# Moving the fp16 high/low split of the expert weights from the attention phase into the expert tile loop, with a two-slot staging buffer

A Trainium2 kernel in raw Bass, reviewed for correctness before it was run.

## The reference

~~~python
import numpy as np
import jax
import jax.numpy as jnp
def _softmax(x, axis=-1):
    return jax.nn.softmax(x, axis=axis)
def _gelu(x):
    return jax.nn.gelu(x, approximate=True)
def _silu(x):
    return jax.nn.silu(x)
def _sigmoid(x):
    return jax.nn.sigmoid(x)
def _layernorm(x, axis=-1, eps=1e-05):
    m = jnp.mean(x, axis=axis, keepdims=True)
    v = jnp.var(x, axis=axis, keepdims=True)
    return (x - m) / jnp.sqrt(v + eps)
def _scatter_add(tgt, idx, src, axis=0):
    return tgt.at[idx].add(src)
def _segment_sum(src, seg, n):
    return jax.ops.segment_sum(src, seg, n)
kernel_name = 'mk_xattn_ffn_d1_seqx_r4_f4103c'
def setup_inputs(seed: int=0):
    np.random.seed(seed)
    _w = jnp.asarray
    def _rec_inputs():
        import jax
        import jax.numpy as jnp
        _rk = jax.random.key(seed)
        x = -7.109e-05 + 0.9999 * jax.random.normal(jax.random.fold_in(_rk, 1), (4, 512, 512), jnp.float32)
        _lenS = 512 - jax.random.randint(jax.random.fold_in(_rk, 7), (4,), 0, max(1, 512 // 4) + 1, jnp.int32)
        _lenS2 = 512 - jax.random.randint(jax.random.fold_in(_rk, 8), (4,), 0, max(1, 512 // 4) + 1, jnp.int32)
        _ctx_512P = jax.random.normal(jax.random.fold_in(_rk, 11), (4, 16, 128), jnp.float32)
        _ctx_512c = jax.random.dirichlet(jax.random.fold_in(_rk, 511), 0.3 * jnp.ones((16,), jnp.float32), (4, 512))
        _ctx_512t = jnp.einsum('bsk,bkd->bsd', _ctx_512c, _ctx_512P)
        _ctx_512t = _ctx_512t * jax.lax.rsqrt(jnp.mean(jnp.square(_ctx_512t)) + 1e-12) * 0.953939
        ctx_512 = 2.81802e-05 + 1.00001 * (_ctx_512t + 0.3 * jax.random.normal(jax.random.fold_in(_rk, 611), (4, 512, 128), jnp.float32))
        return (x, ctx_512)
    x, ctx_512 = _rec_inputs()
    def _L0_xattn_setup():
        import jax, jax.numpy as jnp
        import numpy as np
        EPS = 1e-06
        IMAGE_DIMS = 512
        key = jax.random.key(seed)
        k1, k2, k3 = jax.random.split(key, 3)
        B, I, J, D = (16, 512, 512, 128)
        p = jax.random.normal(k1, (B, I, J), dtype=jnp.float32)
        k_v = jax.random.normal(k2, (B, J, D), dtype=jnp.float32)
        W_k = jax.random.normal(k3, (D, D), dtype=jnp.float32) * (1.0 / np.sqrt(D))
        b_k = jnp.zeros((D,), dtype=jnp.float32)
        ln_gamma = jnp.ones((J,), dtype=jnp.float32)
        ln_beta = jnp.zeros((J,), dtype=jnp.float32)
        return {'p': p, 'k_v': k_v, 'W_k': W_k, 'b_k': b_k, 'ln_gamma': ln_gamma, 'ln_beta': ln_beta}
    _L0_xattn_all = _L0_xattn_setup()
    _L0_xattn_in = {k: v for k, v in _L0_xattn_all.items() if k in ('W_k', 'b_k', 'ln_gamma', 'ln_beta')}
    del _L0_xattn_all
    def _L0_ffn_setup():
        import jax, jax.numpy as jnp
        import numpy as np
        TOP_K = 2
        key = jax.random.key(seed)
        ks = jax.random.split(key, 5)
        B, T, D, E, H = (4, 512, 512, 8, 352)
        s = 1.0 / np.sqrt(D)
        sh = 1.0 / np.sqrt(H)
        return {'x': jax.random.normal(ks[0], (B, T, D), dtype=jnp.float32), 'Wg': jax.random.normal(ks[1], (E, D), dtype=jnp.float32) * s, 'W1': jax.random.normal(ks[2], (E, H, D), dtype=jnp.float32) * s, 'W2': jax.random.normal(ks[3], (E, H, D), dtype=jnp.float32) * s, 'W3': jax.random.normal(ks[4], (E, D, H), dtype=jnp.float32) * sh}
    _L0_ffn_all = _L0_ffn_setup()
    _L0_ffn_in = {k: v for k, v in _L0_ffn_all.items() if k in ('Wg', 'W1', 'W2', 'W3')}
    del _L0_ffn_all
    return {'x': x, 'ctx_512': ctx_512, 'L0_xattn_W_k': _L0_xattn_in['W_k'], 'L0_xattn_b_k': _L0_xattn_in['b_k'], 'L0_xattn_ln_gamma': _L0_xattn_in['ln_gamma'], 'L0_xattn_ln_beta': _L0_xattn_in['ln_beta'], 'L0_ffn_Wg': _L0_ffn_in['Wg'], 'L0_ffn_W1': _L0_ffn_in['W1'], 'L0_ffn_W2': _L0_ffn_in['W2'], 'L0_ffn_W3': _L0_ffn_in['W3']}
def reference(x, ctx_512, L0_xattn_W_k, L0_xattn_b_k, L0_xattn_ln_gamma, L0_xattn_ln_beta, L0_ffn_Wg, L0_ffn_W1, L0_ffn_W2, L0_ffn_W3):
    import jax
    import jax.numpy as jnp
    def _L0_xattn_ref(p, k_v, W_k, b_k, ln_gamma, ln_beta):
        import jax, jax.numpy as jnp
        import numpy as np
        EPS = 1e-06
        IMAGE_DIMS = 512
        kv = k_v @ W_k.T + b_k
        out = jnp.einsum('bij,bjd->bid', p, kv)
        scale = IMAGE_DIMS ** (-0.5)
        sim = jnp.einsum('bid,bjd->bij', out, kv) * scale
        mu = jnp.mean(sim, axis=-1, keepdims=True)
        var = jnp.var(sim, axis=-1, keepdims=True)
        sim = (sim - mu) * jax.lax.rsqrt(var + EPS) * ln_gamma + ln_beta
        attn = jax.nn.softmax(sim, axis=-1)
        return attn
    def _L0_ffn_ref(x, Wg, W1, W2, W3):
        import jax, jax.numpy as jnp
        import numpy as np
        TOP_K = 2
        E = Wg.shape[0]
        scores = jnp.einsum('btd,ed->bte', x, Wg)
        topk_s, topk_i = jax.lax.top_k(scores, TOP_K)
        probs = jax.nn.softmax(topk_s, axis=-1)
        onehot = (topk_i[..., None] == jnp.arange(E)).astype(x.dtype)
        w = jnp.einsum('btk,btke->bte', probs, onehot)
        y = jnp.zeros_like(x)
        for e in range(E):
            h = jax.nn.silu(jnp.einsum('btd,hd->bth', x, W1[e])) * jnp.einsum('btd,hd->bth', x, W2[e])
            y = y + w[..., e:e + 1] * jnp.einsum('bth,dh->btd', h, W3[e])
        return y
    x = x + _L0_xattn_ref(_layernorm(x, axis=-1), ctx_512, L0_xattn_W_k, L0_xattn_b_k, L0_xattn_ln_gamma, L0_xattn_ln_beta)
    x = x + _L0_ffn_ref(_layernorm(x, axis=-1), L0_ffn_Wg, L0_ffn_W1, L0_ffn_W2, L0_ffn_W3)
    return x
_drawn_inputs = setup_inputs
def setup_inputs(seed=0):
    import zlib
    import numpy as np
    out = dict(_drawn_inputs(seed))
    spreads = {'L0_xattn_b_k': (0.0, 2.0),
     'L0_xattn_ln_gamma': (1.0, 0.6),
     'L0_xattn_ln_beta': (0.0, 2.0)}
    factors = {'ctx_512': 2.93, 'L0_xattn_W_k': 5.095}
    for name, (base, spread) in spreads.items():
        noise = np.random.default_rng([zlib.crc32(name.encode()), seed]).standard_normal(out[name].shape)
        drawn = base * np.exp(spread * noise) if base else spread * noise
        out[name] = jnp.asarray(drawn.astype(out[name].dtype))
    for name, factor in factors.items():
        out[name] = (out[name] * factor).astype(out[name].dtype)
    return out
~~~

## The kernel before

This version passed the check below.

Parts that the change does not touch are left out, as marked.

~~~python
from contextlib import ExitStack
import numpy as np
import concourse.bass as bass
from concourse import mybir
ALU = mybir.AluOpType
ACT = mybir.ActivationFunctionType
F32, F16, BF16, I32, U32 = mybir.dt.float32, mybir.dt.float16, mybir.dt.bfloat16, mybir.dt.int32, mybir.dt.uint32
AX = mybir.AxisListType
P = 128
B, N, D = 4, 512, 512
C = 128
E, H = 8, 352
T = B * N
TPB = N // P
G = T // P
DC = D // P
HCH = [(0, 128), (128, 128), (256, 96)]
HC = len(HCH)
TOPK = 2
NT = (TOPK * T + E * (P - 1)) // P
NQ = NT + 1
ROW = D + 4
XEPS, SEPS = 1e-5, 1e-6
NTHR = T // P
W12N, W3N = DC * 2 * H, HC * D
WH = W12N // 2
WARM_GATHER = 10
NSCALE = 2.0 ** 10
WSCALE = 2.0 ** 15
def wait(eng, sem, value):
    if isinstance(value, int) and value <= 0:
        return
    eng.wait_ge(sem, value)
def build(nc, x, xT, ctxT, wkT, bk, gamma, beta, wgT, w12, w3a, w3b, out):
    ctx = ExitStack()
    with ctx:
        def sb(name, shape, dt=F32):
            return ctx.enter_context(nc.sbuf_tensor(name, shape, dt))
        def sem(name):
            return ctx.enter_context(nc.semaphore(name))
        bank = [ctx.enter_context(nc.psum_tensor(f"bank{i}", [P, 512], F32)) for i in range(8)]
        n_table = nc.dram_tensor("n_table", [T, ROW], F32, kind="Internal").ap()
        SCRATCH = DC * N + T
        W12 = sb("W12", [P, E * W12N + SCRATCH])
        parts = W12[:, 0:E * W12N].bitcast(F16)
        scratch = W12[:, E * W12N:E * W12N + SCRATCH]
        W3 = sb("W3", [P, E * W3N])
        xT_s = scratch[:, 0:DC * N]
        ctx_s = scratch[:, DC * N:SCRATCH]
        wk_s = sb("wk_s", [P, C])
        bk_s = sb("bk_s", [P, 1])
        wg_s = sb("wg_s", [P, DC, E])
        gam_s = sb("gam_s", [P, N])
        beta_s = sb("beta_s", [P, N])
        x_s = sb("x_s", [P, TPB, D])
# ... lines 56 to 66 left out
        ident = sb("ident", [P, P])
        below = sb("below", [P, P], F16)
        ones16 = sb("ones16", [P, P], F16)
        iota = sb("iota", [P, P])
        thr = sb("thr", [P, NTHR])
        tok1 = sb("tok1", [P, G])
# ... lines 73 to 75 left out
        eps_x = sb("eps_x", [P, 1])
        spare_v = sb("spare_v", [1, 16])
        spare_a = sb("spare_a", [P, 2])
        spare_p = sb("spare_p", [1, 16])
        ones = sb("ones", [P, P])
        guard = sb("guard", [P, 2])
        wjunk_a = sb("wjunk_a", [P, WH], BF16)
        wjunk_v = sb("wjunk_v", [P, WH], BF16)
        wsq = sb("wsq", [P, 4])
        wsum = sb("wsum", [P, 2])
        wrs = sb("wrs", [P, 2])
        wsc = sb("wsc", [P, 2])
        wrec = sb("wrec", [P, 2])
        winv = sb("winv", [P, E])
        invt = sb("invt", [P, NQ])
        zero8 = sb("zero8", [P, E])
        ksum = sb("ksum", [P, 1])
        kneg = sb("kneg", [P, 1])
# ... lines 94 to 127 left out
        rf = sb("rf", [P, G * TOPK])
        tfree = sb("tfree", [P, 2 * NQ])
        gidx = sb("gidx", [P, NQ], U32)
        sidx = sb("sidx", [P, NQ], U32)
        gcol = sb("gcol", [P, 2], U32)
        scol = sb("scol", [P, 2], U32)
        ecol = sb("ecol", [P, NQ])
        ecoli = sb("ecoli", [P, NQ], I32)
        oh_r = xT_s[:, 0:G * TOPK * P // 2].bitcast(F16).rearrange("p (c r) -> p c r", r=P)
        oh_q = ctx_s[:, 0:G * TOPK * NQ // 2].bitcast(F16).rearrange("p (c q) -> p c q", q=NQ)
        cmp_t = ctx_s[:, 1024:1024 + NQ * E].rearrange("p (t e) -> p t e", e=E)
        zrow = prod_s
        x_flat = x_s[:, :, :].rearrange("p a n -> p (a n)")
        ng = [x_flat[:, k * ROW:(k + 1) * ROW] for k in range(2)]
        nTm = [v[:, :].bitcast(F16) for v in (kvg_s, kv_s)]
        act_a = [L_s[:, k, 0:H] for k in range(2)]
        hid = [x1_s[:, k, 0:H] for k in range(2)]
# ... lines 145 to 181 left out
        NCONST = 15
# ... lines 183 to 216 left out
        FIRST, PAIRS = 3, (NT - 2 - 3) // 2
        def expert_tiles(eng, body):
# ... lines 219 to 223 left out
            for t in range(FIRST + 2 * PAIRS, NT + 1):
                body(t // 2, t % 2)
        def exists(t):
            return not isinstance(t, int) or 0 <= t < NT
        block = ctx.enter_context(nc.Block())
        @block.sync
        def _(eng):
            xrows = x.rearrange("(g p) d -> g p d", p=P)
            orows = out[0:T, :].rearrange("(g p) d -> g p d", p=P)
            nrows = n_table.rearrange("(g p) d -> g p d", p=P)
            for dst, src in ((wk_s[:, :], wkT), (ctx_s[:, 0:N], ctxT[:, 0:N]), (bk_s[:, :], bk)):
                eng.dma_start(dst, src).then_inc(s_key, 16)
            eng.dma_start(xT_s, xT[0]).then_inc(s_xT, 16)
            for dst, src in ((gam_s[:, :], gamma.to_broadcast([P, N])), (beta_s[:, :], beta.to_broadcast([P, N]))):
                eng.dma_start(dst, src).then_inc(s_gam, 16)
            for i in range(TPB):
                eng.dma_start(x_s[:, i, :], xrows[i]).then_inc(s_xl[i], 16)
            for dst, src in ((wg_s[:, :, :], wgT), (ctx_s[:, N:T], ctxT[:, N:T])):
                eng.dma_start(dst, src).then_inc(s_cin, 16)
            w3v = W3[:, :].rearrange("p (c d) -> p c d", d=D)
            def load_w12(e, s_w, before):
                wait(eng, s_w, 16 * before)
                eng.dma_start(W12[:, bass.ds((e + 1) * W12N, W12N)], w12[bass.ds(e, 1)].rearrange("a p n -> (a p) n")).then_inc(s_w, 16)
            def load_w3(e):
                wait(eng, s_w3, 32 * e)
                one = bass.ds(e, 1)
                eng.dma_start(w3v[:, bass.ds(e * HC, 2), :], w3a[one].rearrange("a p c d -> (a p) c d")).then_inc(s_w3, 16)
                eng.dma_start(w3v[0:HCH[2][1], bass.ds(e * HC + 2, 1), :].rearrange("p c d -> p (c d)"),
                              w3b[one].rearrange("a p d -> (a p) d")).then_inc(s_w3, 16)
            def weights(b, q):
                if q == 1 and real(b + 1):
                    load_w12(2 * b + 2, s_we, b + 1)
                if q == 2 and real(b):
                    load_w3(b)
                if q == 3 and real(b + 1):
                    eng.wait_ge(s_op, b + 2)
                    load_w12(2 * b + 3, s_wo, b + 1)
            load_w12(0, s_we, 0)
            load_w12(1, s_wo, 0)
            def slot(b, i):
                if i == TPB - 1 and real(b + 2) and not (isinstance(b, int) and b < -1):
                    eng.wait_ge(s_op, b + 2)
                    eng.dma_start(xT_s, xT[bass.ds(b + 2, 1)].rearrange("a p n -> p (a n)")).then_inc(s_xT, 16)
                b1, i1 = lag(b, i, 1)
                if real(b1):
                    g = g_of(b1, i1)
                    eng.wait_ge(s_x1, g + 1)
                    eng.dma_start(orows[bass.ds(g, 1)].rearrange("a p d -> (a p) d"), x1_s[:, i1 % 2, :]).then_inc(s_stx[i1 % 2], 16)
                    if real(b1 + 1):
                        eng.dma_start(x_s[:, i1, :], xrows[bass.ds(g + TPB, 1)].rearrange("a p d -> (a p) d")).then_inc(s_xl[i1], 16)
                    eng.wait_ge(s_n, g + 1)
                    eng.dma_start(nrows[bass.ds(g, 1), :, 0:D].rearrange("a p d -> (a p) d"), n_s[:, i1 % 2, :]).then_inc(s_stn[i1 % 2], 16)
            def router_store(b):
                if isinstance(b, int) and b == 0:
# ... lines 278 to 280 left out
                eng.dma_start(nrows[bass.ds((b - 1) * TPB, TPB), :, D:ROW].rearrange("g p k -> p g k"),
                              wrow[:, bass.ds((b - 1) * TPB, TPB), :]).then_inc(s_wst, 16)
            batches(eng, slot, router_store, weights)
            eng.wait_ge(s_zr, 1)
# ... lines 285 to 289 left out
        def _(eng):
# ... lines 291 to 304 left out
            for dst, step, n, first, mul in ((iota, 1, P, 0, 0), (thr, P, NTHR, 0, 0), (tok1, P, G, 1, 1), (dump1, 0, 1, T + 1, 1)):
                eng.iota(dst[:, :], [[step, n]], base=first, channel_multiplier=mul,
                         allow_small_or_imprecise_dtypes=True).then_inc(s_const, 1)
            def scale(b, i):
                g, k = g_of(b, i), i % 2
                eng.wait_ge(s_va, g + 1)
                wait(eng, s_T, g - 1)
                eng.tensor_tensor(alpha[:, k:k + 1], va[:, k:k + 1], half[:, :], ALU.pow).then_inc(s_al, 1)
            def norm(b, i):
                g, k = g_of(b, i), i % 2
                eng.wait_ge(s_sq, g + 1)
                eng.tensor_tensor(vd[:, k:k + 1], ssq[:, k:k + 1], inv_d[:, :], ALU.mult).then_inc(s_vd, 1)
                eng.wait_ge(s_vd, g + 1)
                eng.tensor_tensor(vr[:, k:k + 1], vd[:, k:k + 1], eps_x[:, :], ALU.add).then_inc(s_vr, 1)
                eng.wait_ge(s_vr, g + 1)
                wait(eng, s_n, g - 1)
                eng.tensor_tensor(rstd[:, k:k + 1], vr[:, k:k + 1], half[:, :], ALU.pow).then_inc(s_rs, 1)
                hold(eng, 0, (s_rs, g + 1), (s_stn[k], 16 * (b * TPB // 2 + i // 2)), (s_nTp, g - 1))
                eng.tensor_scalar(n_s[:, k, :], x1_s[:, k, :], xneg[:, k:k + 1], rstd[:, k:k + 1], ALU.add, ALU.mult).then_inc(s_n, 1)
            def gamma_keys(b):
                eng.wait_ge(s_kvc, b + 1)
                wait(eng, s_ngam, 2 if isinstance(b, int) else 0)
                wait(eng, s_S, TPB * b)
                eng.tensor_tensor(kvg_s[:, :], kv_s[:, :], gam_s[:, :], ALU.mult).then_inc(s_kvg, 1)
            def slot(b, i):
                bn_, in_ = lead(b, i)
                if real(bn_):
                    scale(bn_, in_)
                if i == 2 and real(b):
                    eng.wait_ge(s_wsum, 2 * b + 2)
                    wait(eng, s_winv, 2 * b)
                    eng.tensor_tensor(wrs[:, :], wsum[:, :], half[:, 0:1].to_broadcast([P, 2]), ALU.pow).then_inc(s_wrs, 1)
                b1, i1 = lag(b, i, 1)
                if real(b1):
# ... lines 339 to 347 left out
            eng.tensor_tensor(oh_q.rearrange("p (g k) q -> p g (k q)", k=TOPK), oh_q.rearrange("p (g k) q -> p g (k q)", k=TOPK),
                              tok1[:, :, None].to_broadcast([P, G, TOPK * NQ]), ALU.mult).then_inc(s_rq, 1)
            eng.wait_ge(s_idx, 1)
            for i in range(2):
# ... lines 352 to 355 left out
            def gather(j, r):
# ... lines 357 to 361 left out
                wait(eng, s_wm, t - 1)
                eng.tensor_copy(gcol[:, r:r + 1], gidx[:, bass.ds(t, 1)]).then_inc(s_gc, 1)
                hold(eng, 1, (s_gc, t + 1))
                eng.indirect_dma_start(out=ng[r], out_offset=None, in_=n_table,
                                       in_offset=bass.IndirectOffsetOnAxis(ap=gcol[:, r:r + 1], axis=0)).then_inc(s_ng[r], 16)
            def body(j, r):
                gather(j + 1, r)
                t = 2 * j + r - 1
                if exists(t):
                    eng.tensor_copy(scol[:, 1 - r:2 - r], sidx[:, bass.ds(t, 1)]).then_inc(s_scc, 1)
                    hold(eng, 2, (s_scc, t + 1), (s_y, t + 1), (s_sct, 16 * t))
                    eng.indirect_dma_start(out=out, out_offset=bass.IndirectOffsetOnAxis(ap=scol[:, 1 - r:2 - r], axis=0),
                                           in_=ym[1 - r], in_offset=None, compute_op=ALU.add).then_inc(s_sct, 16)
            gather(0, 0)
            gather(0, 1)
# ... lines 377 to 379 left out
        def _(eng):
# ... lines 381 to 387 left out
            def kvj_evac(b):
                eng.wait_ge(s_kvjp, b + 1)
                wait(eng, s_op, b)
                eng.activation(kvj_s[:, :, :].rearrange("p a n -> p (a n)"), bank[1][:, :], ACT.Copy).then_inc(s_kvj, 1)
            def o_evac(b):
                eng.wait_ge(s_op, b + 1)
                wait(eng, s_S, TPB * b)
                wait(eng, s_prod, b)
                eng.activation(oT_s[:, :], bank[1][:, :], ACT.Copy).then_inc(s_o, 1)
            def scaled(b, i):
                g, k = g_of(b, i), i % 2
                eng.wait_ge(s_S, g + 1)
                eng.wait_ge(s_al, g + 1)
                wait(eng, s_x1, g - 1)
                eng.activation(L_s[:, k, :], bank[2 + i][:, :], ACT.Copy, scale=alpha[:, k:k + 1]).then_inc(s_T, 1)
            def slot(b, i):
                b3, i3 = lag(b, i, 3)
                if real(b3):
                    g = g_of(b3, i3)
                    eng.wait_ge(s_nTp, g + 1)
                    eng.wait_ge(s_scp, g + 1)
                    eng.activation(nT_s[:, i3 % 2, :], bank[6][:, :], ACT.Copy).then_inc(s_nT, 1)
                if real(b):
                    g, k = g_of(b, i), i % 2
# ... lines 412 to 419 left out
                if real(b1):
# ... lines 421 to 423 left out
                    wait(eng, s_sq, g)
                    eng.activation(junk[:, :], x1_s[:, k, :], ACT.Square, bias=xneg[:, k:k + 1],
                                   accum_out=ssq[:, k:k + 1]).then_inc(s_sq, 1)
                if i == 2 and real(b + 1):
# ... lines 428 to 430 left out
                if i == 0 and real(b + 1):
                    kvj_evac(b + 1)
                if real(b3) and i3 == 3:
                    eng.wait_ge(s_dl, b3 + 1)
                    cols = bass.ds(b3 * TPB, TPB)
                    eng.activation(edl[:, cols], dlt[:, cols], ACT.Exp).then_inc(s_ed, 1)
            def high_part(e, h, batch, k):
                eng.wait_ge(s_wsc, batch + 1)
                if h == 0:
                    wait(eng, s_lo, 2 * e - 1)
                eng.activation(parts[:, bass.ds(e * 2 * W12N + h * WH, WH)], W12[:, bass.ds((e + 1) * W12N + h * WH, WH)], ACT.Copy,
                               scale=wsc[:, k:k + 1]).then_inc(s_hi, 1)
            def weights(b, q):
                if q == 0 and real(b - 1):
                    high_part(2 * b - 2, 1, b - 1, 0)
                if (q == 1 or q == 2) and real(b - 1):
                    high_part(2 * b - 1, q - 1, b - 1, 1)
                if q < 2 and real(b):
                    eng.wait_ge(s_we, 16 * (b + 1))
                    wait(eng, s_wqp, b)
                    wait(eng, s_wqa, 2 * b + q)
                    eng.activation(wjunk_a[:, :], W12[:, bass.ds((2 * b + 1) * W12N + q * WH, WH)], ACT.Square,
                                   accum_out=wsq[:, q:q + 1]).then_inc(s_wqa, 1)
                if q == 3 and real(b):
                    high_part(2 * b, 0, b, 0)
            eng.wait_ge(s_key, 16 * 3)
            kv_evac(0)
            kvj_evac(0)
            o_evac(0)
            batches(eng, slot, None, weights)
            eng.activation(spare_a[:, 1:2], half[:, :], ACT.Silu)
            def mT_evac(j, r):
                t = 2 * j + r
                if exists(t):
                    eng.wait_ge(s_mTp, t + 1)
                    wait(eng, s_bp, t - 1)
                    eng.activation(nTm[r][:, 0:D], bank[5][:, :], ACT.Copy, scale=NSCALE).then_inc(s_mT, 1)
            def tile(j, r):
                t = 2 * j + r
                if exists(t):
                    eng.wait_ge(s_ap, t + 1)
                    wait(eng, s_h, t - 1)
                    eng.activation(act_a[r], bank[r][:, 0:H], ACT.Silu, scale=invt[:, bass.ds(t, 1)]).then_inc(s_a, 1)
                if exists(t - 1):
                    eng.wait_ge(s_hTp, t)
                    wait(eng, s_yp, t - 2)
                    for c, (_, n) in enumerate(HCH):
                        if c == 0:
                            eng.activation(hT[1 - r][:, 0:2, :].rearrange("p c m -> p (c m)"), bank[6][:, 0:2 * P], ACT.Copy).then_inc(s_hT, 1)
                        if c == 2:
                            eng.activation(hT[1 - r][0:n, 2, :], bank[6][0:n, 2 * P:3 * P], ACT.Copy).then_inc(s_hT, 1)
                mT_evac(j + (1 if r else 0), 1 - r)
                if exists(t - 1):
                    eng.wait_ge(s_yp, t)
                    eng.wait_ge(s_wm, t)
                    wait(eng, s_sct, 16 * (t - 2))
                    eng.activation(ym[1 - r], bank[4 if r else 7][:, :], ACT.Copy, scale=wm[:, 1 - r:2 - r]).then_inc(s_y, 1)
            mT_evac(0, 0)
            eng.wait_ge(s_wx, 1)
            expert_tiles(eng, tile)
        @block.vector
        def _(eng):
            def centre_keys(b):
                eng.wait_ge(s_kv, b + 1)
                eng.tensor_scalar(kneg[:, :], ksum[:, :], -1.0 / N, None, ALU.mult).then_inc(s_kneg, 1)
                eng.wait_ge(s_kneg, b + 1)
                eng.tensor_scalar(kv_s[:, :], kv_s[:, :], kneg[:, 0:1], None, ALU.add).then_inc(s_kvc, 1)
            def gram_copy(b):
                eng.wait_ge(s_Gp, b + 1)
                wait(eng, s_ogp, b)
                eng.tensor_scalar(G_s[:, :], bank[0][:, 0:C], 1.0 / N, None, ALU.mult).then_inc(s_G, 1)
            def square_in(b):
                eng.wait_ge(s_ogp, b + 1)
                eng.wait_ge(s_o, b + 1)
                wait(eng, s_mp, b)
                eng.tensor_tensor(prod_s[:, :], bank[0][:, :], oT_s[:, :], ALU.mult).then_inc(s_prod, 1)
            def mean_square(b):
                eng.wait_ge(s_mp, b + 1)
                eng.tensor_scalar(msq[:, :], bank[1][:, 0:TPB], N * SEPS * XEPS, None, ALU.add).then_inc(s_msq, 1)
            def x_stats(b, i):
                g, k = g_of(b, i), i % 2
# ... lines 512 to 515 left out
            def scale_in(b, i):
# ... lines 517 to 519 left out
                wait(eng, s_al, g - 1)
                eng.tensor_scalar(va[:, k:k + 1], mv[:, k, 1:2], N * SEPS, msq[:, i:i + 1], ALU.mult, ALU.add).then_inc(s_va, 1)
            def router(b):
                cols = bass.ds(b * TPB, TPB)
                eng.wait_ge(s_ti, TPB * (b + 1) + 1)
                eng.tensor_tensor(dlt[:, cols], top[:, :, 1],
                                  top[:, :, 0], ALU.subtract).then_inc(s_dl, 1)
                eng.tensor_copy(wrow[:, cols, 2:4], topi[:, :, 0:2]).then_inc(s_wi, 1)
            def router_weights(b):
                cols = bass.ds(b * TPB, TPB)
                eng.wait_ge(s_ed, b + 1)
                eng.tensor_scalar(wden[:, cols], edl[:, cols], 1.0, None, ALU.add).then_inc(s_wd, 1)
                eng.wait_ge(s_wd, b + 1)
                w1 = wrow[:, cols, 0:1].rearrange("p g a -> p (g a)")
                w2 = wrow[:, cols, 1:2].rearrange("p g a -> p (g a)")
                eng.reciprocal(w1, wden[:, cols]).then_inc(s_w1, 1)
                eng.wait_ge(s_w1, b + 1)
                eng.tensor_tensor(w2, edl[:, cols], w1, ALU.mult).then_inc(s_w2, 1)
            def weight_sums(b):
                eng.wait_ge(s_wqp, b + 1)
                wait(eng, s_wrs, b)
                eng.tensor_reduce(wsum[:, :], bank[7][:, E:E + 4].rearrange("p (k h) -> p k h", h=2), AX.X, ALU.add).then_inc(s_wsum, 1)
                eng.wait_ge(s_wsum, 2 * b + 1)
                eng.tensor_tensor(wsum[:, :], wsum[:, :], guard[:, :], ALU.max).then_inc(s_wsum, 1)
            def weight_scale(b):
                eng.wait_ge(s_wrs, b + 1)
                wait(eng, s_lo, 4 * b)
                eng.tensor_scalar(wsc[:, :], wrs[:, :], WSCALE, None, ALU.mult).then_inc(s_wsc, 1)
                eng.reciprocal(wrec[:, :], wrs[:, :]).then_inc(s_winv, 1)
                eng.wait_ge(s_winv, 2 * b + 1)
                eng.tensor_scalar(winv[:, bass.ds(2 * b, 2)], wrec[:, :], 1.0 / (WSCALE * NSCALE), None, ALU.mult).then_inc(s_winv, 1)
            def low_part(e, h, k):
                eng.wait_ge(s_hi, 2 * e + h + 1)
                if k == 1:
                    wait(eng, s_lo, 2 * e)
                high = parts[:, bass.ds(e * 2 * W12N + h * WH, WH)]
                eng.scalar_tensor_tensor(parts[:, bass.ds(e * 2 * W12N + W12N + h * WH, WH)], W12[:, bass.ds((e + 1) * W12N + h * WH, WH)],
                                         wsc[:, k:k + 1], high, ALU.mult, ALU.subtract).then_inc(s_lo, 1)
            def weights(b, q):
                if real(b - 1):
                    if q < 2:
                        low_part(2 * b - 2, q, 0)
                    else:
                        low_part(2 * b - 1, q - 2, 1)
                if q < 2 and real(b):
                    eng.wait_ge(s_wo, 16 * (b + 1))
                    wait(eng, s_wqp, b)
                    first = isinstance(b, int) and b == 0
                    for h in ([[], [0, 1]][q] if first else [q]):
                        half_w = W12[:, bass.ds((2 * b + 2) * W12N + h * WH, WH)]
                        wait(eng, s_wqv, 2 * b + h)
                        eng.scalar_tensor_tensor(wjunk_v[:, :], half_w, 1.0, half_w, ALU.mult, ALU.mult,
                                                 accum_out=wsq[:, 2 + h:3 + h]).then_inc(s_wqv, 1)
                if q == 3 and real(b):
                    weight_scale(b)
            def slot(b, i):
                if i == 3 and real(b + 1):
                    square_in(b + 1)
# ... lines 578 to 588 left out
                if real(b1):
# ... lines 590 to 598 left out
                    eng.wait_ge(s_x1, g + 1)
                    eng.tensor_scalar(xneg[:, k:k + 1], xsum[:, k:k + 1], -1.0 / D, None, ALU.mult).then_inc(s_xn, 1)
                if i == TPB - 1 and real(bn_):
                    mean_square(bn_)
# ... lines 603 to 629 left out
            eng.wait_ge(s_gam, 16 * 2)
            eng.tensor_scalar(gam_s[:, :], gam_s[:, :], -1.0, None, ALU.mult).then_inc(s_ngam, 1)
            eng.tensor_scalar(beta_s[:, :], beta_s[:, :], -1.0, None, ALU.mult).then_inc(s_ngam, 1)
            gram_copy(0)
            batches(eng, slot)
            steps = [0]
            def then(ins):
                steps[0] += 1
                ins.then_inc(s_r, 1)
                eng.wait_ge(s_r, steps[0])
            eng.wait_ge(s_const, NCONST)
            eng.wait_ge(s_wi, B)
            eng.wait_ge(s_lo, 2 * E)
            eng.tensor_tensor(oh[:, :, :, :], wrow[:, :, 2:4, None].to_broadcast([P, G, TOPK, E]),
                              iota[:, None, None, 0:E].to_broadcast([P, G, TOPK, E]), ALU.is_equal).then_inc(s_oh, 1)
            router_weights(B - 1)
            eng.wait_ge(s_cntp, 1)
            then(eng.tensor_reduce(cnt[:, :], bank[1][:, 0:G * TOPK * E].rearrange("p (c e) -> p e c", e=E), AX.X, ALU.add))
            then(eng.tensor_tensor(cmp_n[:, :, :], cnt[:, :, None].to_broadcast([P, E, NTHR]),
                                   thr[:, None, :].to_broadcast([P, E, NTHR]), ALU.is_gt))
            then(eng.tensor_reduce(ntile[:, :], cmp_n[:, :, :], AX.X, ALU.add))
            then(eng.tensor_tensor_scan(tend[:, :], ntile[:, :], zero8[:, :], 0.0, ALU.add, ALU.add))
            then(eng.tensor_tensor(start[:, :], tend[:, :], ntile[:, :], ALU.subtract))
            then(eng.tensor_scalar(start[:, :], start[:, :], float(P), None, ALU.mult))
            then(eng.tensor_tensor(base[:, :, :], bank[0][:, 0:G * E].rearrange("p (g e) -> p g e", e=E),
                                   start[:, None, :].to_broadcast([P, G, E]), ALU.add))
            then(eng.tensor_tensor(pick[:, :, :].rearrange("p (g k) e -> p g k e", k=TOPK), oh[:, :, :, :],
                                   base[:, :, None, :].to_broadcast([P, G, TOPK, E]), ALU.mult))
            then(eng.tensor_reduce(pos[:, :], pick[:, :, :], AX.X, ALU.add))
# ... lines 659 to 664 left out
            steps[0] += 1
            then(eng.tensor_copy(rf[:, :], ri[:, :]))
            eng.tensor_tensor(oh_q, qf[:, :, None].to_broadcast([P, G * TOPK, NQ]),
                              iota[:, None, 0:NQ].to_broadcast([P, G * TOPK, NQ]), ALU.is_equal).then_inc(s_ohq, 1)
            for h in range(2):
                cols = slice(h * G * TOPK // 2, (h + 1) * G * TOPK // 2)
                eng.tensor_tensor(oh_r[:, cols, :], rf[:, cols, None].to_broadcast([P, G * TOPK // 2, P]),
                                  iota[:, None, :].to_broadcast([P, G * TOPK // 2, P]), ALU.is_equal).then_inc(s_ohr, 1)
            eng.wait_ge(s_tab, 1)
            eng.tensor_scalar(gidx[:, :], bank[2][:, 0:NQ], -1.0, 0.0, ALU.add, ALU.max).then_inc(s_idx, 1)
            then(eng.tensor_tensor(cmp_t, iota[:, 0:NQ, None].to_broadcast([P, NQ, E]),
                                   tend[:, None, :].to_broadcast([P, NQ, E]), ALU.is_ge))
            then(eng.tensor_reduce(ecol[:, :], cmp_t, AX.X, ALU.add))
            then(eng.tensor_scalar(ecol[:, :], ecol[:, :], float(E - 1), None, ALU.min))
            eng.tensor_copy(ecoli[:, :], ecol[:, :]).then_inc(s_et, 1)
            then(eng.tensor_scalar(tfree[:, 0:NQ], bank[2][:, 0:NQ], 0.0, dump1[:, 0:1], ALU.is_equal, ALU.mult))
            eng.scalar_tensor_tensor(sidx[:, :], bank[2][:, 0:NQ], -1.0, tfree[:, 0:NQ], ALU.add, ALU.add).then_inc(s_idx, 1)
            then(eng.tensor_tensor(cmp_t, ecol[:, :, None].to_broadcast([P, NQ, E]),
                                   iota[:, None, 0:E].to_broadcast([P, NQ, E]), ALU.is_equal))
            then(eng.tensor_tensor(cmp_t, cmp_t, winv[:, None, :].to_broadcast([P, NQ, E]), ALU.mult))
            eng.tensor_reduce(invt[:, :], cmp_t, AX.X, ALU.add).then_inc(s_wx, 1)
            def low_rows(j, r):
                t = 2 * j + r
                if not exists(t):
                    return
                eng.wait_ge(s_mT, t + 1)
                eng.scalar_tensor_tensor(nTm[r][:, D:2 * D], bank[5][:, :], NSCALE, nTm[r][:, 0:D], ALU.mult,
                                         ALU.subtract).then_inc(s_ml, 1)
            def tile(j, r):
                t = 2 * j + r
                if not exists(t):
                    return
                eng.wait_ge(s_ng[r], 16 * (j + 1))
                wait(eng, s_wm, t)
                eng.tensor_scalar(wsel[:, :], ng[r][:, D + 2:D + 4], ecol[:, bass.ds(t, 1)], None, ALU.is_equal).then_inc(s_ws, 1)
                hold(eng, 7, (s_ws, t + 1), (s_y, t - 1))
                eng.tensor_tensor_reduce(wmul[:, :], wsel[:, :], ng[r][:, D:D + 2], 1.0, 0.0, ALU.mult, ALU.add,
                                         wm[:, r:r + 1]).then_inc(s_wm, 1)
                eng.wait_ge(s_a, t + 1)
                eng.wait_ge(s_bp, t + 1)
                wait(eng, s_hTp, t - 1)
                eng.scalar_tensor_tensor(hid[r], bank[2 + r][:, 0:H], invt[:, bass.ds(t, 1)], act_a[r], ALU.mult, ALU.mult).then_inc(s_h, 1)
                low_rows(j + (1 if r else 0), 1 - r)
            low_rows(0, 0)
            expert_tiles(eng, tile)
        @block.tensor
        def _(eng):
            def warm(moving, times):
                for _ in range(times):
                    eng.matmul(bank[7][:, 0:moving.shape[-1]], ones16[:, :], moving, start=True, stop=True)
            def keys(b):
                wait(eng, s_prod, b)
                eng.matmul(bank[0][:, :], wk_s[:, :], ctx_s[:, bass.ds(b * N, N)], start=True, stop=True).then_inc(s_kvp, 1)
            def turn_keys(b):
                eng.wait_ge(s_kvc, b + 1)
# ... lines 720 to 729 left out
            def outs(b):
                eng.wait_ge(s_xT, 16 * (b + 1))
                eng.wait_ge(s_kvj, b + 1)
                for c in range(DC):
                    mm = eng.matmul(bank[1][:, :], kvj_s[:, c, :], xT_s[:, c * N:(c + 1) * N], start=(c == 0), stop=(c == DC - 1))
                mm.then_inc(s_op, 1)
            def gram_outs(b):
                eng.wait_ge(s_G, b + 1)
# ... lines 738 to 810 left out
            for s in range(1, G):
                for k in range(TOPK):
                    eng.matmul(bank[0][:, s * E:G * E], ones16[:, :], oh[:, 0:G - s, k, :], start=False,
                               stop=False, skip_group_check=True)
            eng.matmul(bank[0][:, 0:G * E], below[:, :], oh[:, :, 1, :], start=False, stop=True)
            eng.matmul(bank[1][:, 0:G * TOPK * E], ones16[:, :], oh[:, :, :, :].rearrange("p g k e -> p (g k e)"),
                       start=True, stop=True).then_inc(s_cntp, 1)
            eng.wait_ge(s_rq, 1)
            for c in range(G * TOPK):
                if c % G == 0:
                    eng.wait_ge(s_ohr, c // G + 1)
                mm = eng.matmul(bank[2][:, 0:NQ], oh_r[:, c, :], oh_q[:, c, :], start=(c == 0), stop=(c == G * TOPK - 1))
            mm.then_inc(s_tab, 1)
            warm(oh_r[:, 0:4, :].rearrange("p c r -> p (c r)"), WARM_GATHER)
            def turn_rows(j, r):
                if not exists(2 * j + r):
                    return
                t = 2 * j + r
                eng.wait_ge(s_ng[r], 16 * (j + 1))
                wait(eng, s_mT, t)
                wait(eng, s_ml, t)
                for c in range(DC):
                    mm = eng.transpose(bank[5][:, c * P:(c + 1) * P], ng[r][:, c * P:(c + 1) * P], ident[:, :])
                mm.then_inc(s_mTp, 1)
            def up(e, which, r):
                for c in range(DC):
                    n_high, n_low = [nTm[r][:, k * D + c * P:k * D + (c + 1) * P] for k in range(2)]
                    w_high, w_low = [parts[:, bass.ds((2 * e + k) * W12N + (2 * c + which) * H, H)] for k in range(2)]
                    for k, (n_, w_) in enumerate(((n_high, w_high), (n_high, w_low), (n_low, w_high))):
                        mm = eng.matmul(bank[2 * which + r][:, 0:H], n_, w_, start=(c == 0 and k == 0),
                                        stop=(c == DC - 1 and k == 2))
                return mm
            def tile(j, r):
                t = 2 * j + r
                if exists(t):
                    e = eng.value_load(ecoli[0:1, bass.ds(t, 1)], min_val=0, max_val=E - 1)
                    eng.wait_ge(s_ml, t + 1)
                    wait(eng, s_a, t - 1)
                    up(e, 0, r).then_inc(s_ap, 1)
                if exists(t - 1):
                    eng.wait_ge(s_h, t)
                    wait(eng, s_hT, 2 * (t - 1))
                    for c, (h0, n) in enumerate(HCH):
                        mm = eng.transpose(bank[6][0:n, c * P:(c + 1) * P], hid[1 - r][:, h0:h0 + n], ident[:, :])
                    mm.then_inc(s_hTp, 1)
                if exists(t):
                    wait(eng, s_h, t - 1)
                    up(e, 1, r).then_inc(s_bp, 1)
                turn_rows(j + (1 if r else 0), 1 - r)
                if exists(t - 1):
                    e = eng.value_load(ecoli[0:1, bass.ds(t - 1, 1)], min_val=0, max_val=E - 1)
                    eng.wait_ge(s_w3, 32 * e + 32)
                    eng.wait_ge(s_hT, 2 * t)
                    wait(eng, s_y, t - 2)
                    for c, (h0, n) in enumerate(HCH):
                        mm = eng.matmul(bank[4 if r else 7][:, :], hT[1 - r][0:n, c, :],
                                        W3[0:n, bass.ds(e * W3N + c * D, D)], start=(c == 0), stop=(c == HC - 1))
                    mm.then_inc(s_yp, 1)
            eng.wait_ge(s_et, 1)
            eng.wait_ge(s_lo, 2 * E)
            turn_rows(0, 0)
            expert_tiles(eng, tile)
def kernel(x, ctx_512, L0_xattn_W_k, L0_xattn_b_k, L0_xattn_ln_gamma, L0_xattn_ln_beta, L0_ffn_Wg, L0_ffn_W1, L0_ffn_W2, L0_ffn_W3):
    import concourse.bacc as bacc
    from concourse.bass_utils import run_bass_kernel_spmd
    def chunks(a):
        return np.ascontiguousarray(a.reshape(-1, P, a.shape[-1]).transpose(1, 0, 2))
    x = np.asarray(x)
    w1, w2, w3 = np.asarray(L0_ffn_W1), np.asarray(L0_ffn_W2), np.asarray(L0_ffn_W3)
    w12 = np.stack([w1.transpose(0, 2, 1), w2.transpose(0, 2, 1)], axis=2)
    w3t = w3.transpose(0, 2, 1)
    arrays = {
# ... lines 883 to 895 left out
    aps = [nc.dram_tensor(f"in_{k}", v.shape, F32, kind="ExternalInput").ap() for k, v in arrays.items()]
    out = nc.dram_tensor("out_0", [T + P, D], F32, kind="ExternalOutput").ap()
# ... lines 898 to 901 left out
~~~

## The change

The old kernel split every expert's W1/W2 into fp16 high and low parts during the attention batches, shifted in place inside `W12`. The new version keeps `W12` as plain fp32 and splits the weights of tile t+1 during tile t, into one of two slots of `stage`. ScalarE makes the high part and VectorE the low part, chunk by chunk, with a per-tile scale `wscalet` picked by expert. Outside the expert phase `stage` also serves as `xT_s`, `ctx_s`, the one-hot tables and the square-sum junk, which takes the split off the attention phase's critical path.

~~~diff
--- before.py
+++ after.py
@@ -23,9 +23,9 @@
 XEPS, SEPS = 1e-5, 1e-6
 NTHR = T // P
 W12N, W3N = DC * 2 * H, HC * D
 WH = W12N // 2
-WARM_GATHER = 10
+WARM_GATHER = 20
 NSCALE = 2.0 ** 10
 WSCALE = 2.0 ** 15
 def wait(eng, sem, value):
     if isinstance(value, int) and value <= 0:
@@ -39,15 +39,15 @@
         def sem(name):
             return ctx.enter_context(nc.semaphore(name))
         bank = [ctx.enter_context(nc.psum_tensor(f"bank{i}", [P, 512], F32)) for i in range(8)]
         n_table = nc.dram_tensor("n_table", [T, ROW], F32, kind="Internal").ap()
-        SCRATCH = DC * N + T
-        W12 = sb("W12", [P, E * W12N + SCRATCH])
-        parts = W12[:, 0:E * W12N].bitcast(F16)
-        scratch = W12[:, E * W12N:E * W12N + SCRATCH]
+        W12 = sb("W12", [P, E * W12N])
+        stage = sb("stage", [P, 2 * W12N])
+        parts = [[stage[:, r * W12N:(r + 1) * W12N].bitcast(F16)[:, k * W12N:(k + 1) * W12N] for k in range(2)] for r in range(2)]
         W3 = sb("W3", [P, E * W3N])
-        xT_s = scratch[:, 0:DC * N]
-        ctx_s = scratch[:, DC * N:SCRATCH]
+        xT_s = stage[:, 0:DC * N]
+        ctx_s = stage[:, DC * N:DC * N + T]
+        wjunk_a, wjunk_v = [stage[:, DC * N + T + k * WH // 2:DC * N + T + (k + 1) * WH // 2].bitcast(BF16) for k in range(2)]
         wk_s = sb("wk_s", [P, C])
         bk_s = sb("bk_s", [P, 1])
         wg_s = sb("wg_s", [P, DC, E])
         gam_s = sb("gam_s", [P, N])
@@ -78,14 +78,13 @@
         spare_a = sb("spare_a", [P, 2])
         spare_p = sb("spare_p", [1, 16])
         ones = sb("ones", [P, P])
         guard = sb("guard", [P, 2])
-        wjunk_a = sb("wjunk_a", [P, WH], BF16)
-        wjunk_v = sb("wjunk_v", [P, WH], BF16)
         wsq = sb("wsq", [P, 4])
         wsum = sb("wsum", [P, 2])
         wrs = sb("wrs", [P, 2])
-        wsc = sb("wsc", [P, 2])
+        wscale = sb("wscale", [P, E])
+        wscalet = sb("wscalet", [P, NQ])
         wrec = sb("wrec", [P, 2])
         winv = sb("winv", [P, E])
         invt = sb("invt", [P, NQ])
         zero8 = sb("zero8", [P, E])
@@ -134,9 +133,9 @@
         ecol = sb("ecol", [P, NQ])
         ecoli = sb("ecoli", [P, NQ], I32)
         oh_r = xT_s[:, 0:G * TOPK * P // 2].bitcast(F16).rearrange("p (c r) -> p c r", r=P)
         oh_q = ctx_s[:, 0:G * TOPK * NQ // 2].bitcast(F16).rearrange("p (c q) -> p c q", q=NQ)
-        cmp_t = ctx_s[:, 1024:1024 + NQ * E].rearrange("p (t e) -> p t e", e=E)
+        cmp_t, cmp_u = [ctx_s[:, 1024 + k * NQ * E:1024 + (k + 1) * NQ * E].rearrange("p (t e) -> p t e", e=E) for k in range(2)]
         zrow = prod_s
         x_flat = x_s[:, :, :].rearrange("p a n -> p (a n)")
         ng = [x_flat[:, k * ROW:(k + 1) * ROW] for k in range(2)]
         nTm = [v[:, :].bitcast(F16) for v in (kvg_s, kv_s)]
@@ -242,9 +241,9 @@
                 eng.dma_start(dst, src).then_inc(s_cin, 16)
             w3v = W3[:, :].rearrange("p (c d) -> p c d", d=D)
             def load_w12(e, s_w, before):
                 wait(eng, s_w, 16 * before)
-                eng.dma_start(W12[:, bass.ds((e + 1) * W12N, W12N)], w12[bass.ds(e, 1)].rearrange("a p n -> (a p) n")).then_inc(s_w, 16)
+                eng.dma_start(W12[:, bass.ds(e * W12N, W12N)], w12[bass.ds(e, 1)].rearrange("a p n -> (a p) n")).then_inc(s_w, 16)
             def load_w3(e):
                 wait(eng, s_w3, 32 * e)
                 one = bass.ds(e, 1)
                 eng.dma_start(w3v[:, bass.ds(e * HC, 2), :], w3a[one].rearrange("a p c d -> (a p) c d")).then_inc(s_w3, 16)
@@ -255,9 +254,8 @@
                     load_w12(2 * b + 2, s_we, b + 1)
                 if q == 2 and real(b):
                     load_w3(b)
                 if q == 3 and real(b + 1):
-                    eng.wait_ge(s_op, b + 2)
                     load_w12(2 * b + 3, s_wo, b + 1)
             load_w12(0, s_we, 0)
             load_w12(1, s_wo, 0)
             def slot(b, i):
@@ -433,27 +431,15 @@
                 if real(b3) and i3 == 3:
                     eng.wait_ge(s_dl, b3 + 1)
                     cols = bass.ds(b3 * TPB, TPB)
                     eng.activation(edl[:, cols], dlt[:, cols], ACT.Exp).then_inc(s_ed, 1)
-            def high_part(e, h, batch, k):
-                eng.wait_ge(s_wsc, batch + 1)
-                if h == 0:
-                    wait(eng, s_lo, 2 * e - 1)
-                eng.activation(parts[:, bass.ds(e * 2 * W12N + h * WH, WH)], W12[:, bass.ds((e + 1) * W12N + h * WH, WH)], ACT.Copy,
-                               scale=wsc[:, k:k + 1]).then_inc(s_hi, 1)
             def weights(b, q):
-                if q == 0 and real(b - 1):
-                    high_part(2 * b - 2, 1, b - 1, 0)
-                if (q == 1 or q == 2) and real(b - 1):
-                    high_part(2 * b - 1, q - 1, b - 1, 1)
                 if q < 2 and real(b):
                     eng.wait_ge(s_we, 16 * (b + 1))
                     wait(eng, s_wqp, b)
                     wait(eng, s_wqa, 2 * b + q)
-                    eng.activation(wjunk_a[:, :], W12[:, bass.ds((2 * b + 1) * W12N + q * WH, WH)], ACT.Square,
+                    eng.activation(wjunk_a, W12[:, bass.ds(2 * b * W12N + q * WH, WH)], ACT.Square,
                                    accum_out=wsq[:, q:q + 1]).then_inc(s_wqa, 1)
-                if q == 3 and real(b):
-                    high_part(2 * b, 0, b, 0)
             eng.wait_ge(s_key, 16 * 3)
             kv_evac(0)
             kvj_evac(0)
             o_evac(0)
@@ -464,10 +450,22 @@
                 if exists(t):
                     eng.wait_ge(s_mTp, t + 1)
                     wait(eng, s_bp, t - 1)
                     eng.activation(nTm[r][:, 0:D], bank[5][:, :], ACT.Copy, scale=NSCALE).then_inc(s_mT, 1)
+            def high_parts(j, r, chunks, e):
+                t = 2 * j + r
+                wait(eng, s_bp, t - 1)
+                for c in chunks:
+                    eng.activation(parts[r][0][:, c * 2 * H:(c + 1) * 2 * H], W12[:, bass.ds(e * W12N + c * 2 * H, 2 * H)], ACT.Copy,
+                                   scale=wscalet[:, bass.ds(t, 1)]).then_inc(s_hi, 1)
+            def expert_of(t):
+                return eng.value_load(ecoli[0:1, bass.ds(t, 1)], min_val=0, max_val=E - 1)
             def tile(j, r):
                 t = 2 * j + r
+                j1, r1 = j + (1 if r else 0), 1 - r
+                if exists(t + 1):
+                    e = expert_of(t + 1)
+                    high_parts(j1, r1, (0, 1), e)
                 if exists(t):
                     eng.wait_ge(s_ap, t + 1)
                     wait(eng, s_h, t - 1)
                     eng.activation(act_a[r], bank[r][:, 0:H], ACT.Silu, scale=invt[:, bass.ds(t, 1)]).then_inc(s_a, 1)
@@ -478,16 +476,23 @@
                         if c == 0:
                             eng.activation(hT[1 - r][:, 0:2, :].rearrange("p c m -> p (c m)"), bank[6][:, 0:2 * P], ACT.Copy).then_inc(s_hT, 1)
                         if c == 2:
                             eng.activation(hT[1 - r][0:n, 2, :], bank[6][0:n, 2 * P:3 * P], ACT.Copy).then_inc(s_hT, 1)
-                mT_evac(j + (1 if r else 0), 1 - r)
+                if exists(t + 1):
+                    high_parts(j1, r1, (2, 3), e)
+                mT_evac(j1, r1)
                 if exists(t - 1):
                     eng.wait_ge(s_yp, t)
                     eng.wait_ge(s_wm, t)
                     wait(eng, s_sct, 16 * (t - 2))
                     eng.activation(ym[1 - r], bank[4 if r else 7][:, :], ACT.Copy, scale=wm[:, 1 - r:2 - r]).then_inc(s_y, 1)
+            eng.wait_ge(s_wx, 2)
+            eng.wait_ge(s_et, 1)
+            eng.wait_ge(s_tab, 1)
+            eng.wait_ge(s_we, 16 * E // 2)
+            eng.wait_ge(s_wo, 16 * E // 2)
+            high_parts(0, 0, range(DC), expert_of(0))
             mT_evac(0, 0)
-            eng.wait_ge(s_wx, 1)
             expert_tiles(eng, tile)
         @block.vector
         def _(eng):
             def centre_keys(b):
@@ -542,34 +547,21 @@
                 eng.wait_ge(s_wsum, 2 * b + 1)
                 eng.tensor_tensor(wsum[:, :], wsum[:, :], guard[:, :], ALU.max).then_inc(s_wsum, 1)
             def weight_scale(b):
                 eng.wait_ge(s_wrs, b + 1)
-                wait(eng, s_lo, 4 * b)
-                eng.tensor_scalar(wsc[:, :], wrs[:, :], WSCALE, None, ALU.mult).then_inc(s_wsc, 1)
+                eng.tensor_scalar(wscale[:, bass.ds(2 * b, 2)], wrs[:, :], WSCALE, None, ALU.mult).then_inc(s_wsc, 1)
                 eng.reciprocal(wrec[:, :], wrs[:, :]).then_inc(s_winv, 1)
                 eng.wait_ge(s_winv, 2 * b + 1)
                 eng.tensor_scalar(winv[:, bass.ds(2 * b, 2)], wrec[:, :], 1.0 / (WSCALE * NSCALE), None, ALU.mult).then_inc(s_winv, 1)
-            def low_part(e, h, k):
-                eng.wait_ge(s_hi, 2 * e + h + 1)
-                if k == 1:
-                    wait(eng, s_lo, 2 * e)
-                high = parts[:, bass.ds(e * 2 * W12N + h * WH, WH)]
-                eng.scalar_tensor_tensor(parts[:, bass.ds(e * 2 * W12N + W12N + h * WH, WH)], W12[:, bass.ds((e + 1) * W12N + h * WH, WH)],
-                                         wsc[:, k:k + 1], high, ALU.mult, ALU.subtract).then_inc(s_lo, 1)
             def weights(b, q):
-                if real(b - 1):
-                    if q < 2:
-                        low_part(2 * b - 2, q, 0)
-                    else:
-                        low_part(2 * b - 1, q - 2, 1)
                 if q < 2 and real(b):
                     eng.wait_ge(s_wo, 16 * (b + 1))
                     wait(eng, s_wqp, b)
                     first = isinstance(b, int) and b == 0
                     for h in ([[], [0, 1]][q] if first else [q]):
-                        half_w = W12[:, bass.ds((2 * b + 2) * W12N + h * WH, WH)]
+                        half_w = W12[:, bass.ds((2 * b + 1) * W12N + h * WH, WH)]
                         wait(eng, s_wqv, 2 * b + h)
-                        eng.scalar_tensor_tensor(wjunk_v[:, :], half_w, 1.0, half_w, ALU.mult, ALU.mult,
+                        eng.scalar_tensor_tensor(wjunk_v, half_w, 1.0, half_w, ALU.mult, ALU.mult,
                                                  accum_out=wsq[:, 2 + h:3 + h]).then_inc(s_wqv, 1)
                 if q == 3 and real(b):
                     weight_scale(b)
             def slot(b, i):
@@ -638,9 +630,9 @@
                 ins.then_inc(s_r, 1)
                 eng.wait_ge(s_r, steps[0])
             eng.wait_ge(s_const, NCONST)
             eng.wait_ge(s_wi, B)
-            eng.wait_ge(s_lo, 2 * E)
+            eng.wait_ge(s_op, B)
             eng.tensor_tensor(oh[:, :, :, :], wrow[:, :, 2:4, None].to_broadcast([P, G, TOPK, E]),
                               iota[:, None, None, 0:E].to_broadcast([P, G, TOPK, E]), ALU.is_equal).then_inc(s_oh, 1)
             router_weights(B - 1)
             eng.wait_ge(s_cntp, 1)
@@ -676,14 +668,28 @@
                                    tend[:, None, :].to_broadcast([P, NQ, E]), ALU.is_ge))
             then(eng.tensor_reduce(ecol[:, :], cmp_t, AX.X, ALU.add))
             then(eng.tensor_scalar(ecol[:, :], ecol[:, :], float(E - 1), None, ALU.min))
             eng.tensor_copy(ecoli[:, :], ecol[:, :]).then_inc(s_et, 1)
+            eng.wait_ge(s_wsc, B)
+            eng.wait_ge(s_winv, 2 * B)
+            then(eng.tensor_tensor(cmp_t, ecol[:, :, None].to_broadcast([P, NQ, E]),
+                                   iota[:, None, 0:E].to_broadcast([P, NQ, E]), ALU.is_equal))
+            then(eng.tensor_tensor(cmp_u, cmp_t, wscale[:, None, :].to_broadcast([P, NQ, E]), ALU.mult))
+            eng.tensor_reduce(wscalet[:, :], cmp_u, AX.X, ALU.add).then_inc(s_wx, 1)
+            then(eng.tensor_tensor(cmp_t, cmp_t, winv[:, None, :].to_broadcast([P, NQ, E]), ALU.mult))
+            eng.tensor_reduce(invt[:, :], cmp_t, AX.X, ALU.add).then_inc(s_wx, 1)
             then(eng.tensor_scalar(tfree[:, 0:NQ], bank[2][:, 0:NQ], 0.0, dump1[:, 0:1], ALU.is_equal, ALU.mult))
             eng.scalar_tensor_tensor(sidx[:, :], bank[2][:, 0:NQ], -1.0, tfree[:, 0:NQ], ALU.add, ALU.add).then_inc(s_idx, 1)
-            then(eng.tensor_tensor(cmp_t, ecol[:, :, None].to_broadcast([P, NQ, E]),
-                                   iota[:, None, 0:E].to_broadcast([P, NQ, E]), ALU.is_equal))
-            then(eng.tensor_tensor(cmp_t, cmp_t, winv[:, None, :].to_broadcast([P, NQ, E]), ALU.mult))
-            eng.tensor_reduce(invt[:, :], cmp_t, AX.X, ALU.add).then_inc(s_wx, 1)
+            def low_parts(j, r):
+                t = 2 * j + r
+                if not exists(t):
+                    return
+                e = eng.value_load(ecoli[0:1, bass.ds(t, 1)], min_val=0, max_val=E - 1)
+                for c in range(DC):
+                    cols = slice(c * 2 * H, (c + 1) * 2 * H)
+                    eng.wait_ge(s_hi, DC * t + c + 1)
+                    eng.scalar_tensor_tensor(parts[r][1][:, cols], W12[:, bass.ds(e * W12N + c * 2 * H, 2 * H)],
+                                             wscalet[:, bass.ds(t, 1)], parts[r][0][:, cols], ALU.mult, ALU.subtract).then_inc(s_lo, 1)
             def low_rows(j, r):
                 t = 2 * j + r
                 if not exists(t):
                     return
@@ -699,13 +705,17 @@
                 eng.tensor_scalar(wsel[:, :], ng[r][:, D + 2:D + 4], ecol[:, bass.ds(t, 1)], None, ALU.is_equal).then_inc(s_ws, 1)
                 hold(eng, 7, (s_ws, t + 1), (s_y, t - 1))
                 eng.tensor_tensor_reduce(wmul[:, :], wsel[:, :], ng[r][:, D:D + 2], 1.0, 0.0, ALU.mult, ALU.add,
                                          wm[:, r:r + 1]).then_inc(s_wm, 1)
+                low_parts(j + (1 if r else 0), 1 - r)
                 eng.wait_ge(s_a, t + 1)
                 eng.wait_ge(s_bp, t + 1)
                 wait(eng, s_hTp, t - 1)
                 eng.scalar_tensor_tensor(hid[r], bank[2 + r][:, 0:H], invt[:, bass.ds(t, 1)], act_a[r], ALU.mult, ALU.mult).then_inc(s_h, 1)
                 low_rows(j + (1 if r else 0), 1 - r)
+            eng.wait_ge(s_wx, 2)
+            eng.wait_ge(s_et, 1)
+            low_parts(0, 0)
             low_rows(0, 0)
             expert_tiles(eng, tile)
         @block.tensor
         def _(eng):
@@ -820,9 +830,9 @@
                 if c % G == 0:
                     eng.wait_ge(s_ohr, c // G + 1)
                 mm = eng.matmul(bank[2][:, 0:NQ], oh_r[:, c, :], oh_q[:, c, :], start=(c == 0), stop=(c == G * TOPK - 1))
             mm.then_inc(s_tab, 1)
-            warm(oh_r[:, 0:4, :].rearrange("p c r -> p (c r)"), WARM_GATHER)
+            warm(oh[:, :, :, :].rearrange("p g k e -> p (g k e)"), WARM_GATHER)
             def turn_rows(j, r):
                 if not exists(2 * j + r):
                     return
                 t = 2 * j + r
@@ -831,32 +841,33 @@
                 wait(eng, s_ml, t)
                 for c in range(DC):
                     mm = eng.transpose(bank[5][:, c * P:(c + 1) * P], ng[r][:, c * P:(c + 1) * P], ident[:, :])
                 mm.then_inc(s_mTp, 1)
-            def up(e, which, r):
+            def up(t, which, r):
                 for c in range(DC):
                     n_high, n_low = [nTm[r][:, k * D + c * P:k * D + (c + 1) * P] for k in range(2)]
-                    w_high, w_low = [parts[:, bass.ds((2 * e + k) * W12N + (2 * c + which) * H, H)] for k in range(2)]
+                    w_high, w_low = [parts[r][k][:, (2 * c + which) * H:(2 * c + which + 1) * H] for k in range(2)]
+                    if which == 0:
+                        eng.wait_ge(s_lo, DC * t + c + 1)
                     for k, (n_, w_) in enumerate(((n_high, w_high), (n_high, w_low), (n_low, w_high))):
                         mm = eng.matmul(bank[2 * which + r][:, 0:H], n_, w_, start=(c == 0 and k == 0),
                                         stop=(c == DC - 1 and k == 2))
                 return mm
             def tile(j, r):
                 t = 2 * j + r
                 if exists(t):
-                    e = eng.value_load(ecoli[0:1, bass.ds(t, 1)], min_val=0, max_val=E - 1)
                     eng.wait_ge(s_ml, t + 1)
                     wait(eng, s_a, t - 1)
-                    up(e, 0, r).then_inc(s_ap, 1)
+                    up(t, 0, r).then_inc(s_ap, 1)
                 if exists(t - 1):
                     eng.wait_ge(s_h, t)
                     wait(eng, s_hT, 2 * (t - 1))
                     for c, (h0, n) in enumerate(HCH):
                         mm = eng.transpose(bank[6][0:n, c * P:(c + 1) * P], hid[1 - r][:, h0:h0 + n], ident[:, :])
                     mm.then_inc(s_hTp, 1)
                 if exists(t):
                     wait(eng, s_h, t - 1)
-                    up(e, 1, r).then_inc(s_bp, 1)
+                    up(t, 1, r).then_inc(s_bp, 1)
                 turn_rows(j + (1 if r else 0), 1 - r)
                 if exists(t - 1):
                     e = eng.value_load(ecoli[0:1, bass.ds(t - 1, 1)], min_val=0, max_val=E - 1)
                     eng.wait_ge(s_w3, 32 * e + 32)
@@ -866,9 +877,8 @@
                         mm = eng.matmul(bank[4 if r else 7][:, :], hT[1 - r][0:n, c, :],
                                         W3[0:n, bass.ds(e * W3N + c * D, D)], start=(c == 0), stop=(c == HC - 1))
                     mm.then_inc(s_yp, 1)
             eng.wait_ge(s_et, 1)
-            eng.wait_ge(s_lo, 2 * E)
             turn_rows(0, 0)
             expert_tiles(eng, tile)
 def kernel(x, ctx_512, L0_xattn_W_k, L0_xattn_b_k, L0_xattn_ln_gamma, L0_xattn_ln_beta, L0_ffn_Wg, L0_ffn_W1, L0_ffn_W2, L0_ffn_W3):
     import concourse.bacc as bacc
~~~

## The check

The check is the build for the chip, then a run in the instruction-level simulator with its race detector on. The run must end, and the outputs must be finite and agree with the reference within bounds. The ways it can end:

A. it passes
B. a data race: two accesses to the same memory (SBUF, PSUM or DRAM) that nothing orders, a PSUM bank conflict among them
C. a semaphore race: a wait that different increments can meet, or an increment or clear that is not ordered with a wait and can change what the wait sees
D. deadlock or hang: instructions wait on each other for ever, whether the build finds the cycle, the simulator stops, or the run times out
E. NaN or inf turns up in an output or on the way
F. wrong values: finite, but they differ from the reference by more than the check allows
G. a read of memory that was never written or still holds another tile's data, or an access out of bounds
H. the build refuses the kernel: no space, an operand or instruction that the hardware rules do not allow, or a check of the builder such as low-precision accumulation
I. the chip stops the program with an error

## The review, before the run

**`stage` overlays (least trusted).** In fp32 columns:
- `xT_s`/`oh_r` take 0–2047 and `ctx_s` 2048–4095. Inside `ctx_s`, `oh_q` takes 2048–2687, `cmp_t` 3072–3391 and `cmp_u` 3392–3711.
- `wjunk_a` takes 4096–4799 and `wjunk_v` 4800–5503.
- `parts[0]` takes 0–2815 (high part to 1407). `parts[1]` takes 2816–5631 (high part to 4223).

The first `high_parts(0, 0, range(DC), ...)` overwrites `oh_r`. ScalarE waits for `s_tab`, set by the last PE matmul that reads it. The warm matmuls after that point now read `oh`, which lies outside `stage`.

The first low part covers the rest of `oh_r` and all of `oh_q`. VectorE has already waited for `s_tab`, and GpSimd's multiply of `oh_q` precedes it through `s_rq`.

Tile 1's high part covers `cmp_t` and `cmp_u`. `eng.wait_ge(s_wx, 2)` needs both reductions, and there are exactly two increments.

Slot 1 also covers the junk buffers. Their last writes feed `s_wqa`/`s_wqv`, then `s_wqp`, `s_wsum`, `s_wrs`, `s_wsc`, `wscalet` and `s_wx`, so both engines are ordered behind them.

VectorE's one-hot writes over `xT_s` and `ctx_s` wait for `s_op >= B`, after PE's last `outs`.

**Slot reuse.** High parts of tile u wait for `s_bp >= u-1`, which means `up(u-2, 1)` has finished with the same slot. The low part waits for `s_hi` of the same chunk and inherits that order. PE waits for `s_lo >= DC*t+c+1` before chunk c of W1. By the W2 pass all four chunks are known to be present.

**Counts.** NT is 39, so `s_hi` and `s_lo` each reach 156: four before the loop for tile 0, then four per tile up to t+1 = 38. The last dynamic t is 36, so t+1 = 37 is in range. Tiles 38 and 39 start no further split. `s_we` and `s_wo` get four loads each, 64, matching `16 * E // 2`.

**Deadlock.** VectorE tile t waits in `low_parts(t+1)` for ScalarE's chunks 2 and 3.
- Those follow ScalarE's Silu(t) and the hT copy of t-1.
- They need PE `up(t, 0)` and the transposes of `hid(t-1)`.
- PE in turn needs `s_lo` for tile t, `s_ml >= t+1` and `s_h >= t`, all produced in VectorE tile t-1.

`wm(t)` comes before `low_parts(t+1)`, so the gather that waits on `s_wm` is not held up. Start-up is also acyclic.

**Scale buffers.** Dropping `wait(eng, s_lo, 4 * b)` leaves `wrec` reuse guarded. GpSimd waits for `s_winv >= 2b` before the `s_wrs` that VectorE waits on. `wscale` has its own columns per batch. VectorE waits for `s_wsc >= 4`, `s_winv >= 8` and `s_wx >= 2` before the same-engine reads.

**PSUM.** `tfree` and `sidx` now read `bank[2]` later. They still precede `low_rows(0, 0)` on VectorE, and PE waits for `s_ml` before any write to that bank. The warm matmuls touch only `bank[7]`, 256 columns.

**W12.** It no longer overlaps `xT_s`, so removing the `s_op` wait from the odd loads is sound. Squares read experts 2b and 2b+1 at their new offsets. VectorE's low-part reads are ordered after the loads through `s_hi`.

**Layout and numerics.** Chunk c holds 2H columns and `up` picks `(2 * c + which) * H`, which agrees with the split. The scaling formula is the old one, and every column of a slot is written before it is read. `value_load` on ScalarE and VectorE follows `s_et`, with e in 0–7.

**Space.** The new buffers cost about 174 floats, roughly 700 bytes per partition. The visible large tensors leave little under the roughly 208 KiB that the Trainium skill's SBUF page calls usable. Some allocations are not shown, so this cannot be closed fully.

Chances: A 86%, B 4%, C 1%, D 2%, E 1%, F 1%, G 1%, H 4%, I 0%.

Forecast: A.

## The result

The version passed the check.

## Which parts matter

Each of these was run through the same check:

- the change without its part at lines 680 to 824 (from `then(eng.tensor_scalar(tfree[:, 0:NQ], bank[2][:, 0:NQ], 0.0, dump1[:,`) of the kernel before: deadlocked ("DeadlockException: Deadlock detected! / simulate(): machine quiescent with 9 timeline(s) still parked — deadlock: /   core 0 I-1020: parked on SemWait { wait: SyncWait { sync_type: semaphore, id: 122, ant_name: Some("s_wx"), wait_mode: sem_ge_imm, wait_value: Some(2), wait_reg: None }, receive_overhead_ns: 4 }")

## Why

**Scale counts.** `wscalet` and `invt` are both ready only after two increments of `s_wx`. In the new VectorE code `eng.tensor_reduce(wscalet[:, :], cmp_u, AX.X, ALU.add).then_inc(s_wx, 1)` comes first, and the reduction into `invt` adds the second. ScalarE's `eng.wait_ge(s_wx, 2)` before its first `high_parts` therefore ends.

The run without lines 680 to 824 decides this point. That part starts where both reductions are inserted, so leaving it out restores the old tail with a single increment, and `s_wx` stops at 1. The wait for 2 that remains is ScalarE's, ahead of its tile loop. It waits for a VectorE increment that no instruction issues, which is a shortage and not a cycle. The message names `s_wx` and `wait_value: Some(2)`.

The same part also holds `low_parts`, the only source of `s_lo` left in the changed code. PE's `eng.wait_ge(s_lo, DC * t + c + 1)` would have starved as well. That run does not separate the two.

**Overlays in `stage`.** Slot 0 (columns 0–2815) covers `oh_r` and `oh_q`. ScalarE waits for `s_tab`, which the last matmul that reads them raises. The warm matmuls follow `s_tab` in PE order, so they had to leave `oh_r`; they now read `oh`. Left on `oh_r`, they would have had nothing to order them with tile 0's high part. That slip was not run alone: the deadlocked run restored the old `warm` line, but ScalarE stopped before its first `high_parts`.

Slot 1 (2816–5631) covers `cmp_t`, `cmp_u` and both junk buffers. `s_wx` at 2 is behind both reductions, and they depend on the junk writes through the square sums. The one-hot writes over `xT_s` and `ctx_s` wait for `eng.wait_ge(s_op, B)`, which replaces the old `s_lo` wait. It is not the sole order in sight: VectorE's `square_in` waits for `s_o`, which ScalarE's `o_evac` raises after its own wait for `s_op`. Leaving the new wait out was not run.

**Slot reuse.** In tile t, ScalarE writes the slot of t+1 after `s_bp` has reached t, so `up(t-1, 1)` has finished with that slot. VectorE's chunk waits for `eng.wait_ge(s_hi, DC * t + c + 1)` and inherits that order. A second order stands beside it: in tile t-1 ScalarE's `mT_evac` waits for `s_mTp` from the transposes that PE issues after `up(t-1, 1)`. A lower wait was not run.

**Order of waits in the loop.** In VectorE's tile t, `low_parts` for t+1 stands before the waits on `s_a` and `s_bp`. In ScalarE's tile t, chunks 2 and 3 for t+1 stand after the Silu and the `hT` copies. VectorE thus waits for ScalarE, and ScalarE waits for PE's `up(t, 0)` and its transposes. Up to those transposes PE needs what VectorE and ScalarE gave in tile t-1 or earlier, so no cycle closes there. With 39 tiles, `s_hi` and `s_lo` both end at 156.

**Numbers.** The split formula is unchanged. `wscalet` takes the scale of the expert in `ecol`, as `invt` takes the inverse, so both match `ecoli`. Chunk c holds W1 and W2 side by side, and `up` slices `(2 * c + which) * H` from it.

**Not settled.** The pass shows that no fault was caught over the whole program. No run tests the overlay waits, the slot waits or the `warm` move one by one, so those accounts rest on reading the code.

## On a chip

The pass shows nothing about speed: whether 20 narrower warm matmuls keep the array at full clock depends on activity windows of about 3.4 µs that start at no fixed point, as the Trainium skill's TensorE page states. No run on a chip is shown.

## The review in hindsight

The forecast was right. Two steps decided it: laying every overlay of `stage` out in columns with its last reader, and following the waits of VectorE, ScalarE and PE round one tile.

The line "there are exactly two increments" is the one that the run with a part left out bears on. With one of those two reductions gone, `s_wx` never reached 2 and the program hung.

The review also saw that the warm matmuls now read outside `stage`, and why that matters. It did not say that `low_parts` is now the only producer of `s_lo`, but its counts cover this.

The doubt about space could not be closed from the visible allocations. The added amount, 174 floats, was counted correctly, and the build accepted it.

## What to carry to other kernels

When a change raises the value that a wait expects, count the increments on the producing engine again and change both sides together; here the new wait for 2 without the second reduction hung the program. When work moves from one phase to another, list every wait on its old semaphore and find the new producer of each. Where an engine reads what it has itself just written, look for a semaphore wait between the two, since the Trainium skill's VectorE page reports stale reads without one.
